# A change to a kernel

A Trainium2 kernel in Tile. Each change is traced through the code before it is run; then its result is given, and at the end why.

## The inputs

From the reference program:

~~~python
kernel_name = 'mk_flamingo_gated_d4_seqx_r4_a2a067'
~~~

The reference program's inputs, by name, type and shape:

~~~text
x: float32 [16, 128, 256]
ctx_1024: float32 [16, 128, 256]
fside_Bx1xSxS2_0: float32 [16, 1, 128, 128]
mask_BxSxS2_bk0: bool [16, 128, 128]
mask_BxS2_bk0: bool [16, 128]
g_xattn: float32 [4]
g_ffn: float32 [4]
L0_xattn_Wq: float32 [256, 256]
L0_xattn_bq: float32 [256]
L0_xattn_Wk: float32 [256, 256]
L0_xattn_bk: float32 [256]
L0_xattn_Wv: float32 [256, 256]
L0_xattn_bv: float32 [256]
L0_xattn_Wo: float32 [256, 256]
L0_xattn_bo: float32 [256]
L0_ffn_router_w: float32 [8, 256]
L0_ffn_gate_w: float32 [8, 704, 256]
L0_ffn_up_w: float32 [8, 704, 256]
L0_ffn_down_w: float32 [8, 256, 704]
L1_xattn_Wq: float32 [256, 256]
L1_xattn_bq: float32 [256]
L1_xattn_Wk: float32 [256, 256]
L1_xattn_bk: float32 [256]
L1_xattn_Wv: float32 [256, 256]
L1_xattn_bv: float32 [256]
L1_xattn_Wout: float32 [256, 256]
L1_xattn_bout: float32 [256]
L1_ffn_gate_w: float32 [8, 256]
L1_ffn_gate_bias: float32 [8]
L1_ffn_w1: float32 [8, 512, 256]
L1_ffn_w2: float32 [8, 256, 512]
L1_ffn_w3: float32 [8, 512, 256]
L1_ffn_sw1: float32 [512, 256]
L1_ffn_sw2: float32 [256, 512]
L1_ffn_sw3: float32 [512, 256]
L2_xattn_Wq: float32 [256, 256]
L2_xattn_bq: float32 [256]
L2_xattn_Wk: float32 [256, 256]
L2_xattn_bk: float32 [256]
L2_xattn_Wv: float32 [256, 256]
L2_xattn_bv: float32 [256]
L2_xattn_Wo: float32 [256, 256]
L2_xattn_bo: float32 [256]
L2_ffn_phi_w: float32 [2048, 256]
L2_ffn_phi_b: float32 [2048]
L2_ffn_expert_w: float32 [64, 256, 256]
L2_ffn_expert_b: float32 [64, 256]
L3_xattn_W_Q: float32 [256, 1024]
L3_xattn_W_K: float32 [256, 1024]
L3_xattn_W_V: float32 [256, 1024]
L3_xattn_W_O: float32 [1024, 256]
L3_ffn_Wq: float32 [256, 512]
L3_ffn_bq: float32 [512]
L3_ffn_bn_gamma: float32 [64]
L3_ffn_bn_beta: float32 [64]
L3_ffn_sub_key0: float32 [32, 32]
L3_ffn_sub_key1: float32 [32, 32]
L3_ffn_expert_down: float32 [256, 256]
L3_ffn_expert_up: float32 [256, 256]
~~~

## The kernel

This version passes the check below. Parts that the changes do not touch are left out, as marked.

~~~python
from contextlib import ExitStack
import numpy as np
import concourse.bacc as bacc
import concourse.bass as bass
import concourse.tile as tile
from concourse import mybir
from concourse._compat import with_exitstack
from concourse.bass_utils import run_bass_kernel_spmd
from concourse.masks import make_identity
F32 = mybir.dt.float32
I32 = mybir.dt.int32
BF16 = mybir.dt.bfloat16
AF = mybir.ActivationFunctionType
ALU = mybir.AluOpType
AX = mybir.AxisListType
P = 128
B, S, D = 16, 128, 256
NH = 16
NG, GT = 4, 512
ENGINES = {mybir.EngineType.PE, mybir.EngineType.Activation, mybir.EngineType.DVE, mybir.EngineType.Pool}
HUGE = 2.0 ** 100
SENT = -1.0e30
FOUND = 1.0e30
WSLOT = 4352
NBLK0 = B * S // P + 7
NBLK1 = 2 * B * S // P + 7
FEW0 = B * S // P + 4
FEW1 = 2 * B * S // P + 4
@with_exitstack
def flamingo_gated(ctx: ExitStack, tc: tile.TileContext, a, out):
    nc = tc.nc
    const = ctx.enter_context(tc.tile_pool(name="const", bufs=1))
    resid = ctx.enter_context(tc.tile_pool(name="resid", bufs=1))
    xtp = ctx.enter_context(tc.tile_pool(name="xtp", bufs=4))
    wp = ctx.enter_context(tc.tile_pool(name="wp", bufs=4))
    small = ctx.enter_context(tc.tile_pool(name="small", bufs=6))
    row = ctx.enter_context(tc.tile_pool(name="row", bufs=4))
    psum = ctx.enter_context(tc.tile_pool(name="psum", bufs=8, space=bass.MemoryType.PSUM))
    def bank(name):
        return psum.tile([P, 512], F32, tag="ps", name=name)
    def broadcast(ap, n):
        return ap.rearrange("(o n) -> o n", o=1).to_broadcast([P, n])
    xb = [resid.tile([P, D], F32, tag=f"x{b}", name=f"x{b}") for b in range(B)]
    def load_x(b):
        nc.sync.dma_start(out=xb[b], in_=a["x"][b])
    for b in range(2):
        load_x(b)
    gates = const.tile([P, 8], F32, name="gates")
# ... lines 49 to 51 left out
    def gate_x(layer):
        return gates[:, layer : layer + 1]
    def gate_f(layer):
        return gates[:, 4 + layer : 5 + layer]
    ident = const.tile([P, P], F32, name="ident")
    make_identity(nc, ident)
    nhalf = const.tile([P, 1], F32, name="nhalf")
    nc.gpsimd.memset(nhalf, -0.5)
    ones = const.tile([P, P], F32, name="ones")
    nc.gpsimd.memset(ones, 1.0)
    before = const.tile([P, P], F32, name="before")
# ... lines 63 to 65 left out
    def counting(n, step, name):
        i = const.tile([P, n], I32, name=f"{name}i")
        nc.gpsimd.iota(i, pattern=[[step, n]], base=0, channel_multiplier=0)
        f = const.tile([P, n], F32, name=name)
        nc.vector.tensor_copy(f, i)
        return f
    count = counting(P, 1, "count")
    steps = counting(16, P, "steps")
    tiles = counting(2 * B, P, "tiles")
    parti = const.tile([P, 1], I32, name="parti")
    nc.gpsimd.iota(parti, pattern=[[0, 1]], base=0, channel_multiplier=1)
    part = const.tile([P, 1], F32, name="part")
    nc.vector.tensor_copy(part, parti)
    pari = const.tile([P, 1], I32, name="pari")
    nc.vector.tensor_scalar(pari, parti, 4, 1, ALU.arith_shift_right, ALU.bitwise_and)
    parity = const.tile([P, 2], F32, name="parity")
    nc.vector.tensor_copy(parity[:, 1:2], pari)
    nc.vector.tensor_scalar(parity[:, 0:1], parity[:, 1:2], -1.0, 1.0, ALU.mult, ALU.add)
    part1 = const.tile([P, 1], F32, name="part1")
    nc.vector.tensor_scalar(part1, part, 1.0, None, ALU.add)
    sparei = const.tile([P, NBLK1], I32, name="sparei")
    nc.gpsimd.iota(sparei, pattern=[[P, NBLK1]], base=2 * B * S + 1, channel_multiplier=1)
    spare = const.tile([P, NBLK1], F32, name="spare")
# ... lines 89 to 92 left out
    def load_slot(src, cols, name, queue=nc.sync):
        t = wp.tile([P, WSLOT], F32, tag="w", name=name)
        queue.dma_start(out=t[:, 0:cols], in_=src)
        return t
    aw = {}
    def load_attention(layer):
        t = wp.tile([P, WSLOT], F32, tag="w", name=f"aw{layer}")
# ... lines 100 to 123 left out
        for n, at in enumerate((3600, 0)):
# ... lines 125 to 136 left out
    ctxp = ctx.enter_context(tc.tile_pool(name="ctxp", bufs=2))
    ctxT = {}
    def load_context(g):
        t = ctxp.tile([P, 2, GT], F32, tag="ctxT", name="ctxT")
        nc.sync.dma_start(out=t, in_=a["ctxT"][:, :, g * GT : (g + 1) * GT])
        ctxT[g] = t
# ... lines 143 to 147 left out
    def rsqrt(dst, src, eps):
        n = src.shape[-1]
        ve = small.tile([P, n], F32, tag=f"ve{n}", name="ve")
        nc.gpsimd.tensor_scalar(ve, src, eps, 1.0, ALU.add, ALU.mult)
        nc.gpsimd.tensor_tensor(dst, ve, nhalf.to_broadcast([P, n]), ALU.pow)
    def mean_rstd(src, eps=1e-5):
        st = small.tile([P, 6], F32, tag="st", name="st")
        nc.vector.bn_stats(out=st, in_=src)
        mv = small.tile([P, 2], F32, tag="mv", name="mv")
        nc.vector.bn_aggr(out=mv, in_=st)
        rs = small.tile([P, 1], F32, tag="rs", name="rs")
        rsqrt(rs, mv[:, 1:2], eps)
        return mv, rs
    def transposed(src, dst):
        pt = bank("pt")
        for c in range(2):
            nc.tensor.transpose(pt[:, c * P : (c + 1) * P], src[:, c * P : (c + 1) * P], ident)
        nc.scalar.copy(dst, pt[:, 0:256].rearrange("p (c t) -> p c t", c=2))
    class Norm:
        def __init__(self, into, keep=None, store=None):
            self.into, self.keep, self.store = into, keep, store
            self.known, self.rows = {}, {}
        def stats(self, b):
            self.known[b] = mean_rstd(xb[b])
        def apply(self, b):
            mv, rs = self.known.pop(b)
            xn = self.keep[b] if self.keep is not None else row.tile([P, D], F32, tag="xn", name="xn")
            nc.vector.tensor_scalar(xn, xb[b], mv[:, 0:1], rs, ALU.subtract, ALU.mult)
            if self.store is not None:
                nc.sync.dma_start(out=self.store[b * S : (b + 1) * S, :], in_=xn)
            self.rows[b] = xn
        def turn(self, b):
            transposed(self.rows.pop(b), self.into(b))
        def whole(self, b):
            self.stats(b)
            self.apply(b)
            self.turn(b)
    def in_groups(tiles, n, make):
        def into(b):
            if b % n == 0:
                tiles[b // n] = make()
            return tiles[b // n][:, :, b % n * S : (b % n + 1) * S]
        return into
    def add_gated(b, ps, gate):
        nc.vector.scalar_tensor_tensor(xb[b], ps, gate, xb[b], ALU.mult, ALU.add)
    def pipeline(n, *stages):
        for t in range(n + len(stages) - 1):
            for k, stage in enumerate(stages):
                if 0 <= t - k < n:
                    stage(t - k)
    def xattn64(layer, wqk, wvo, bias, after=()):
        G = 2
# ... lines 200 to 203 left out
        with ExitStack() as es:
            gp = es.enter_context(tc.tile_pool(name=f"qkv{layer}", bufs=2))
            ap = es.enter_context(tc.tile_pool(name=f"att{layer}", bufs=2))
            kTs, qTs, vs, xnTs, probs, oTs = {}, {}, {}, {}, {}, {}
            def keys(g, c):
                if c == 0:
                    if g + 1 < NG:
                        load_context(g + 1)
                    kTs[g] = wp.tile([P, WSLOT], F32, tag="w", name="kT")[:, 0:4096].rearrange("p (c t) -> p c t", c=8)
                pk = bank("pk")
                for k in range(2):
                    nc.tensor.matmul(
                        pk, lhsT=wk[:, k, c * P : (c + 1) * P], rhs=ctxT[g][:, k, :], start=(k == 0), stop=(k == 1)
                    )
                nc.scalar.copy(kTs[g][:, c, :], pk)
            def queries(g, c):
                if c == 0:
                    qTs[g] = gp.tile([P, 8, gt], F32, tag="qT", name="qT")
                pq = bank("pq")
                for i in range(2):
                    for k in range(2):
                        nc.tensor.matmul(
                            pq[:, i * gt : (i + 1) * gt], lhsT=wq[:, k, (c + i) * P : (c + i + 1) * P],
                            rhs=xnTs[g][:, k, :], start=(k == 0), stop=(k == 1),
                        )
                nc.scalar.copy(qTs[g][:, c : c + 2, :], pq.rearrange("p (c t) -> p c t", c=2))
            def value_rows(b, n):
                if n == 0:
                    vs[b] = gp.tile([P, NH * 64], F32, tag="v", name="v", bufs=3)
                pv = bank("pv")
                for k in range(2):
                    nc.tensor.matmul(
                        pv, lhsT=ctxT[b // 4][:, k, b % 4 * S : (b % 4 + 1) * S], rhs=wv[:, k, n * 512 : (n + 1) * 512],
                        start=(k == 0), stop=(k == 1),
                    )
                nc.vector.tensor_copy(vs[b][:, n * 512 : (n + 1) * 512], pv)
            norm = Norm(in_groups(xnTs, G, lambda: gp.tile([P, 2, gt], F32, tag="xqT", name="xqT"))).whole
            def scores(b, half):
# ... lines 242 to 254 left out
                for j in range(2):
                    e = ap.tile([P, 4, S], F32, tag="e", name="e", bufs=8)
# ... lines 257 to 259 left out
                    mx = small.tile([P, 4], F32, tag="mx", name="mx")
# ... lines 261 to 264 left out
            def normalise(b):
                for e in probs[b][1].values():
                    rec = small.tile([P, 4], F32, tag="rec", name="rec")
                    nc.vector.tensor_reduce(rec, e, AX.X, ALU.add)
                    nc.vector.reciprocal(rec, rec)
                    nc.gpsimd.tensor_tensor(e, e, rec.unsqueeze(2).to_broadcast([P, 4, S]), ALU.mult)
            def turn(b, half):
                tiles = probs[b][1]
                for j in range(2):
                    e = tiles[half, j]
                    pe = bank("pe")
                    for c in range(4):
                        nc.tensor.transpose(pe[:, c * P : (c + 1) * P], e[:, c, :], ident)
                    eT = ap.tile([P, 4, S], F32, tag="eT", name="eT", bufs=6)
                    nc.scalar.copy(eT, pe.rearrange("p (c q) -> p c q", c=4))
                    tiles[half, j] = eT
            def values(b, half):
                if half == 0:
                    oTs[b] = ap.tile([P, 8, S], F32, tag="oT", name="oT")
# ... lines 284 to 293 left out
            def output(b):
                oT = oTs.pop(b)
                po = bank("po")
                for k in range(8):
                    nc.tensor.matmul(po[:, 0:D], lhsT=oT[:, k, :], rhs=wo[:, k, :], start=(k == 0), stop=(k == 7))
                add_gated(b, po[:, 0:D], gate_x(layer))
            for t in range(B + 7 + len(after)):
                for half in range(2):
# ... lines 302 to 309 left out
                    if 0 <= t - 3 < B:
                        value_rows(t - 3, half)
                    if half == 0 and t < B:
                        norm(t)
                    if 0 <= t - 5 < B:
# ... lines 315 to 322 left out
    def xattn16(layer, bias=None, after=None, joining=None):
        w = aw[layer]
        G = 2
        gt = G * S
        after, logits, choose = after
        with ExitStack() as es:
            gp = es.enter_context(tc.tile_pool(name=f"qkv{layer}", bufs=2))
            ap = es.enter_context(tc.tile_pool(name=f"att{layer}", bufs=2))
            wq, wk, wo, bq, bk, tgbo = (w[k] for k in ("wq", "wk", "wo", "bq", "bk", "tgbo"))
            vbuf = []
            for n in range(3):
                v = gp.tile([P, 8, 48], F32, tag=f"v{n}", name="v", bufs=1)
# ... lines 335 to 337 left out
            def keys(g):
                b = g * G
                cT = ctxT[b // 4][:, :, b % 4 * S : (b % 4 + G) * S]
                kT = gp.tile([P, 2, 2, gt], F32, tag="kT", name="kT", bufs=3)
# ... lines 342 to 355 left out
            def value_rows(b):
# ... lines 357 to 366 left out
                )
                if b % 4 == 3 and (b // 4 + 2 <= NG or layer < 2):
                    load_context((b // 4 + 2) % NG)
            def queries(g):
                qT = gp.tile([P, 2, gt], F32, tag="qT", name="qT")
# ... lines 372 to 384 left out
            def fetch(b):
                src, picks, _ = joining
                joined[b] = []
                for i in range(picks):
                    y = gp.tile([P, D], F32, tag=f"got{i}", name=f"got{i}", bufs=4)
                    r0 = (i * B + b) * S
                    nc.sync.dma_start(out=y, in_=src[r0 : r0 + S, :])
                    joined[b].append(y)
            def join(b):
                if b + 3 < B:
                    fetch(b + 3)
                for i, y in enumerate(joined.pop(b)):
                    add_gated(b, y, joining[2](i, b))
            norm = Norm(in_groups(xnTs, G, lambda: gp.tile([P, 2, gt], F32, tag="xqT", name="xqT")))
            def output_bias(b):
                nc.gpsimd.tensor_tensor(xb[b], xb[b], tgbo, ALU.add)
            def scores(b):
# ... lines 402 to 411 left out
                mx = small.tile([P, NH], F32, tag="mx16", name="mx", bufs=3)
                scored[b] = [], mx
                for j in range(4):
                    sc = banks[j].rearrange("p (c k) -> p c k", c=4)
                    if bias is None:
                        nc.vector.tensor_reduce(mx[:, 4 * j : 4 * j + 4], sc, AX.X, ALU.max, negate=True)
                    else:
                        e = ap.tile([P, 4, S], F32, tag="e", name="e", bufs=12)
# ... lines 420 to 427 left out
            def exps(b):
                tiles, mx = scored.pop(b)
                sums[b] = small.tile([P, NH], F32, tag="sums", name="sums", bufs=3)
                probs[b] = []
                for j, sc in enumerate(tiles):
                    e = sc
                    if bias is None:
                        e = ap.tile([P, 4, S], F32, tag="e", name="e", bufs=8)
# ... lines 436 to 442 left out
            def normalise(b):
                rec = sums.pop(b)
                nc.vector.reciprocal(rec, rec)
                if bias is not None:
                    nc.vector.tensor_scalar(rec, rec, added.pop(b)[1], None, ALU.mult)
                for j, e in enumerate(probs[b]):
                    r = rec[:, 4 * j : 4 * j + 4].unsqueeze(2).to_broadcast([P, 4, S])
                    nc.gpsimd.tensor_tensor(e, e, r, ALU.mult)
            def turn(b):
                for j, e in enumerate(probs[b]):
                    pe = bank("pe")
                    for c in range(4):
                        nc.tensor.transpose(pe[:, c * P : (c + 1) * P], e[:, c, :], ident)
                    eT = ap.tile([P, 4, S], F32, tag="eT", name="eT", bufs=8)
                    if bias is None and j % 2 == 0:
                        nc.vector.tensor_copy(eT, pe.rearrange("p (c q) -> p c q", c=4))
                    else:
                        nc.scalar.copy(eT, pe.rearrange("p (c q) -> p c q", c=4))
                    probs[b][j] = eT
            def values(b):
# ... lines 463 to 472 left out
                oT = ap.tile([P, 2, S], F32, tag="oT", name="oT")
                nc.scalar.copy(oT, av[:, 0:256].rearrange("p (c t) -> p c t", c=2))
                heads[b] = oT
            def output(b):
                oT = heads.pop(b)
                outs[b] = bank("po")
                for k in range(2):
                    nc.tensor.matmul(outs[b][:, 0:D], lhsT=oT[:, k, :], rhs=wo[:, k, :], start=(k == 0), stop=(k == 1))
            def add(b):
                add_gated(b, outs.pop(b)[:, 0:D], gate_x(layer))
            added = {}
            bias_load = bias_make = None
            if bias is not None:
                bias_load, make = bias
                def bias_make(b):
                    added[b] = make(b)
            sign = 1.0 if bias is None else -1.0
            if joining is not None:
                for b in range(3):
                    fetch(b)
            stages = (
# ... lines 494 to 496 left out
                (7, add),
                (0, join if joining is not None else None),
                (0, norm.stats),
                (7, after.stats),
# ... lines 501 to 514 left out
            with tc.manual_schedule(engines=ENGINES):
                for t in range(-1, B + 9):
                    for lag, stage in stages:
                        if stage == value_rows:
                            if t % 2 and (t + 1) // 2 < B // G:
                                keys((t + 1) // 2)
                            if t % 2 == 0 and 0 < t // 2 <= B // G:
                                queries(t // 2 - 1)
                        if stage is not None and 0 <= t - lag < B:
                            stage(t - lag)
    def norm_stage(keep=None):
        xnT = {}
        return Norm(in_groups(xnT, 4, lambda: xtp.tile([P, 2, GT], F32, tag="xnT", name="xnT")), keep), xnT
    def pick_mask(pool, vals, best, k, mask):
        top = pool.tile([P, 8], F32, tag="top", name="top")
        nc.vector.memset(top, SENT)
        nc.vector.tensor_copy(top[:, 0:k], best[:, 0:k])
        rep = pool.tile([P, 16], F32, tag="rep", name="rep")
        nc.vector.match_replace(out=rep, in_to_replace=top, in_values=vals, imm_value=FOUND)
        nc.vector.tensor_scalar(mask, rep[:, 0:8], FOUND, None, ALU.is_equal)
    class Routing:
        def __init__(self, layer, pool, npicks, nblk, wr):
            self.layer, self.pool, self.nblk, self.wr = layer, pool, nblk, wr
            self.masks = [pool.tile([P, B, 8], F32, tag=f"mask{i}", name=f"mask{i}") for i in range(npicks)]
            self.all = self.masks[0]
            if npicks > 1:
                self.all = pool.tile([P, B, 8], F32, name="maskall")
            self.cum = pool.tile([P, B + 1, 8], F32, name="cum")
            nc.gpsimd.memset(self.cum[:, 0, :], 0.0)
        def logits(self, b, xT):
            pr = bank("pr")
            for k in range(2):
                nc.tensor.matmul(pr[:, 0:8], lhsT=xT[:, k, :], rhs=self.wr[:, k, :], start=(k == 0), stop=(k == 1))
            return pr[:, 0:8]
        def choose(self, b, vals):
            best = self.pool.tile([P, 8], F32, tag="best", name="best", bufs=2)
            nc.vector.max(out=best, in_=vals)
            pick_mask(self.pool, vals, best, 1, self.masks[0][:, b, :])
            if len(self.masks) > 1:
                pick_mask(self.pool, vals, best, 2, self.all[:, b, :])
                nc.vector.tensor_tensor(self.masks[1][:, b, :], self.all[:, b, :], self.masks[0][:, b, :], ALU.subtract)
            nc.vector.tensor_tensor(self.cum[:, b + 1, :], self.cum[:, b, :], self.all[:, b, :], ALU.add)
        def solve(self):
            nblk, cum = self.nblk, self.cum
            with tc.tile_pool(name=f"solve{self.layer}", bufs=1) as pool:
                self.fill(pool, nblk, cum)
        def fill(self, pool, nblk, cum):
            pn = bank("pn")
# ... lines 563 to 571 left out
            over = pool.tile([P, 8, 16], F32, name="over")
            ends = []
            for i in range(4):
                t = pool.tile([P, 16], F32, tag=f"ends{i}", name=f"ends{i}")
# ... lines 576 to 587 left out
            place = pool.tile([P, B, 8], F32, name="place")
# ... lines 589 to 593 left out
            at = pool.tile([P, n, B], F32, name="at")
            for i, m in enumerate(self.masks):
                own = pool.tile([P, B, 8], F32, tag="own", name="own")
                nc.vector.tensor_tensor(own, place, m, ALU.mult)
                nc.vector.tensor_reduce(at[:, i, :], own, AX.X, ALU.add)
            ati = pool.tile([P, n * B], I32, name="ati")
            nc.vector.tensor_copy(ati, at.rearrange("p n b -> p (n b)"))
            blki = pool.tile([P, n * B], I32, name="blki")
            nc.vector.tensor_scalar(blki, ati, 7, None, ALU.arith_shift_right)
            rowi = pool.tile([P, n * B], I32, name="rowi")
            nc.vector.tensor_scalar(rowi, ati, P - 1, None, ALU.bitwise_and)
            blk = pool.tile([P, n * B], F32, name="blk")
            nc.vector.tensor_copy(blk, blki)
            row = pool.tile([P, n * B], F32, name="row")
            nc.vector.tensor_copy(row, rowi)
            inblk = pool.tile([P, n * B, nblk], F32, name="inblk")
            nc.vector.tensor_tensor(
                inblk, blk.unsqueeze(2).to_broadcast([P, n * B, nblk]),
                count[:, 0:nblk].unsqueeze(1).to_broadcast([P, n * B, nblk]), ALU.is_equal,
            )
            high = pool.tile([P, n * B, nblk], BF16, name="high")
            nc.vector.tensor_tensor(
                high, inblk, tiles[:, 0 : n * B].unsqueeze(2).to_broadcast([P, n * B, nblk]), ALU.mult
            )
            low = pool.tile([P, n * B, nblk], BF16, name="low")
            nc.vector.tensor_scalar(low, inblk, part1, None, ALU.mult)
            found = bank("found")
            for i in range(n * B):
                hot = pool.tile([P, P], BF16, tag="hot", name="hot", bufs=4)
                nc.vector.tensor_scalar(hot, count, row[:, i : i + 1], None, ALU.is_equal)
                for k, t in enumerate((high, low)):
                    nc.tensor.matmul(
                        found[:, 0:nblk], lhsT=hot, rhs=t[:, i, :],
                        start=(i == 0 and k == 0), stop=(i == n * B - 1 and k == 1),
                    )
            tok = pool.tile([P, nblk], I32, name="tok")
            nc.vector.tensor_scalar(tok, found[:, 0:nblk], -1.0, None, ALU.add)
            self.source = self.pool.tile([P, nblk], I32, name="source")
            nc.vector.tensor_scalar(self.source, tok, B * S - 1, None, ALU.bitwise_and)
            idle = pool.tile([P, nblk], F32, name="idle")
            nc.vector.scalar_tensor_tensor(idle, found[:, 0:nblk], 0.0, spare[:, 0:nblk], ALU.is_equal, ALU.mult)
            self.target = self.pool.tile([P, nblk], I32, name="target")
            nc.vector.tensor_tensor(self.target, tok, idle, ALU.add)
            past = pool.tile([P, nblk, 8], F32, name="past")
            nc.vector.tensor_tensor(
                past, end[:, 8:16].unsqueeze(1).to_broadcast([P, nblk, 8]),
                count[:, 0:nblk].unsqueeze(2).to_broadcast([P, nblk, 8]), ALU.is_le,
            )
            expert = pool.tile([P, nblk], F32, name="expert")
            nc.vector.tensor_reduce(expert, past, AX.X, ALU.add)
            nc.vector.tensor_scalar(expert, expert, 7.0, float(P), ALU.min, ALU.mult)
            self.rows = self.pool.tile([P, nblk], I32, name="rows")
            nc.vector.tensor_scalar(self.rows, expert, part, None, ALU.add)
            self.used = self.pool.tile([P, 1], I32, name="used")
            nc.vector.tensor_copy(self.used, end[:, 15:16])
    def sorted_experts(routing, src, inter, few, lead=None):
        layer, nblk = routing.layer, routing.nblk
        nic = (inter + P - 1) // P
        width = 4 * inter + nic * D
        table = src.rearrange("e p c -> (e p) c")
        cuts = [(i0, min(256, inter - i0)) for i0 in range(0, inter, 256)]
        with ExitStack() as es:
            mp = es.enter_context(tc.tile_pool(name=f"moe{layer}", bufs=2))
            weights, tokens, hidden, hiddenT = {}, {}, {}, {}
            def fetch(out, of, rows, j):
                nc.gpsimd.indirect_dma_start(
                    out=out, out_offset=None, in_=of,
                    in_offset=bass.IndirectOffsetOnAxis(ap=rows[:, j : j + 1], axis=0),
                )
            def load(j):
                load_weights(j)
                load_tokens(j)
            def load_weights(j):
                w = wp.tile([P, WSLOT], F32, tag="w", name=f"we{layer}")
                fetch(w[:, 0:width], table, routing.rows, j)
                weights[j] = w
            def load_tokens(j):
                xr = mp.tile([P, D], F32, tag="xr", name="xr", bufs=5)
                fetch(xr, normed[layer], routing.source, j)
                tokens[j] = xr
            def turn_tokens(j):
                xT = mp.tile([P, 2, P], F32, tag="xT", name="xT")
                transposed(tokens[j], xT)
                tokens[j] = xT
            def gate_up(j, cut):
                i0, m = cut
                wgu = weights[j][:, 0 : 4 * inter].rearrange("p (g c i) -> p c g i", g=2, c=2)
                if i0 == 0:
                    hidden[j] = mp.tile([P, inter], F32, tag="h", name="h")
                pg = bank("pg")
                for k in range(2):
                    nc.tensor.matmul(
                        pg[:, 0 : 2 * m].rearrange("p (g i) -> p g i", g=2), lhsT=tokens[j][:, k, :],
                        rhs=wgu[:, k, :, i0 : i0 + m], start=(k == 0), stop=(k == 1),
                    )
                sg = mp.tile([P, 256], F32, tag="sg", name="sg", bufs=3)
                nc.scalar.activation(sg[:, 0:m], pg[:, 0:m], AF.Silu)
                nc.vector.tensor_tensor(hidden[j][:, i0 : i0 + m], sg[:, 0:m], pg[:, m : 2 * m], ALU.mult)
            def turn_hidden(j):
                h = hidden.pop(j)
                hT = mp.tile([P, nic, P], F32, tag="hT", name="hT")
                for c0 in range(0, nic, 4):
# ... lines 696 to 704 left out
                    if full < n:
                        nc.vector.tensor_copy(hT[0:m, c0 + full, :], pt[0:m, full * P : n * P])
                hiddenT[j] = hT
            def down(j):
                wd = weights.pop(j)[:, 4 * inter : width].rearrange("p (c d) -> p c d", c=nic)
                hT = hiddenT.pop(j)
                pd = bank("pd")
                for ic in range(nic):
                    m = min(P, inter - ic * P)
                    nc.tensor.matmul(
                        pd[:, 0:D], lhsT=hT[0:m, ic, :], rhs=wd[0:m, ic, :], start=(ic == 0), stop=(ic == nic - 1)
                    )
                y = mp.tile([P, D], F32, tag="y", name="y", bufs=3)
                nc.vector.tensor_copy(y, pd[:, 0:D])
                i = nc.gpsimd.indirect_dma_start(
                    out=results[layer], in_=y, in_offset=None,
                    out_offset=bass.IndirectOffsetOnAxis(ap=routing.target[:, j : j + 1], axis=0),
                )
                tc.declare_no_dep(i.ins, group=f"results{layer}", reason="each row of results is written once")
                tc.add_to_no_dep_group(f"results{layer}", i.ins)
            def blocks(first, last, ahead):
                for t in range(first - 1, last + 1):
                    if ahead == 3 and first + 3 <= t + 3 < last:
                        load(t + 3)
                    if first <= t < last:
                        gate_up(t, cuts[0])
                    if first <= t - 1 < last:
                        turn_hidden(t - 1)
                    if first <= t + 1 < last:
                        turn_tokens(t + 1)
                    if first <= t < last:
                        for cut in cuts[1:]:
                            gate_up(t, cut)
                    if first <= t - 1 < last:
                        down(t - 1)
                    if ahead == 2 and first + 2 <= t + 1 < last:
                        load_weights(t + 1)
            for j in range(1):
                load(j)
            if lead is not None:
                lead()
            used = nc.values_load(routing.used[0:1, 0:1], min_val=1, max_val=nblk, skip_runtime_bounds_check_because="x")
            with tc.If(used > few):
                for j in range(few, nblk):
                    if j < few + 2:
                        load_weights(j)
                    load_tokens(j)
                blocks(few, nblk, 2)
            for j in range(1,3): load(j)
            blocks(0, few, 3)
    def shared_expert(t, inter, xnT, gate):
        nic = inter // P
        wgu = t[:, 0 : 4 * inter].rearrange("p (g c i) -> p g c i", g=2, c=2)
        wd = t[:, 4 * inter : 4 * inter + nic * D].rearrange("p (c d) -> p c d", c=nic)
        with tc.tile_pool(name="shared", bufs=2) as mp:
            hTs = {}
            def gate_up(g):
                hTs[g] = mp.tile([P, nic, GT], F32, tag="hT", name="hT")
                for ic in range(nic):
                    ps = [bank("pg"), bank("pu")]
                    for i in range(2):
                        for k in range(2):
                            nc.tensor.matmul(
                                ps[i], lhsT=wgu[:, i, k, ic * P : (ic + 1) * P], rhs=xnT[g][:, k, :],
                                start=(k == 0), stop=(k == 1),
                            )
                    sg = mp.tile([P, GT], F32, tag="sg", name="sg", bufs=3)
                    nc.scalar.activation(sg, ps[0], AF.Silu)
                    nc.vector.tensor_tensor(hTs[g][:, ic, :], sg, ps[1], ALU.mult)
            def down(g):
                hT = hTs.pop(g)
                for i in range(4):
                    pd = bank("pd")
                    for ic in range(nic):
                        nc.tensor.matmul(
                            pd[:, 0:D], lhsT=hT[:, ic, i * S : (i + 1) * S], rhs=wd[:, ic, :],
                            start=(ic == 0), stop=(ic == nic - 1),
                        )
                    add_gated(4 * g + i, pd[:, 0:D], gate)
            pipeline(NG, gate_up, down)
    def attention_ffn0():
        with tc.tile_pool(name="r0", bufs=1) as rp:
            wr = rp.tile([P, 2, 8], F32, name="wr0")
            nc.sync.dma_start(out=wr, in_=a["rw0"])
            routing = Routing(0, rp, 1, NBLK0, wr)
            vals = [rp.tile([P, 16], F32, tag=f"lg{i}", name=f"lg{i}") for i in range(2)]
# ... lines 791 to 793 left out
            def into(b):
                turned[b] = rp.tile([P, 2, P], F32, tag="rT", name="rT", bufs=2)
                return turned[b]
            def logits(b):
                nc.vector.tensor_copy(vals[b % 2][:, 0:8], routing.logits(b, turned.pop(b)))
            def choose(b):
                routing.choose(b, vals[b % 2])
            attention0((Norm(into, store=normed[0]), logits, choose))
            routing.solve()
            sorted_experts(routing, a["we0"], 704, FEW0)
        return results[0], 1, lambda i, b: gate_f(0)
    def attention_ffn1(joining):
        with tc.tile_pool(name="r1", bufs=1) as rp:
            wr = rp.tile([P, 2, 8], F32, name="wr1")
            nc.sync.dma_start(out=wr, in_=a["rw1"])
            gb = rp.tile([P, 8], F32, name="gb1")
            nc.sync.dma_start(out=gb, in_=broadcast(a["gb1"], 8))
            routing = Routing(1, rp, 2, NBLK1, wr)
            vals = [rp.tile([P, 16], F32, tag=f"lg{i}", name=f"lg{i}") for i in range(2)]
            for t in vals:
                nc.gpsimd.memset(t, SENT)
            weights = [const.tile([P, B], F32, tag=f"wt{i}", name=f"wt{i}") for i in range(2)]
            xnT = {}
            into = in_groups(xnT, 4, lambda: xtp.tile([P, 2, GT], F32, tag="xnT", name="xnT"))
            known = {}
            def logits(b):
                pr = routing.logits(b, xnT[b // 4][:, :, b % 4 * S : (b % 4 + 1) * S])
                red = small.tile([P, 1], F32, tag="red1", name="red")
                nc.vector.tensor_reduce(red, pr, AX.X, ALU.max, negate=True)
                lg = small.tile([P, 8], F32, tag="lg1", name="lg")
                tot = small.tile([P, 1], F32, tag="tot1", name="tot")
                nc.scalar.activation(lg, pr, AF.Exp, bias=red, accum_out=tot)
                known[b] = lg, tot
            def choose(b):
                lg, tot = known.pop(b)
                nc.vector.reciprocal(tot, tot)
                nc.vector.scalar_tensor_tensor(vals[b % 2][:, 0:8], lg, tot, gb, ALU.mult, ALU.add)
                nc.vector.tensor_tensor(tot, tot, gate_f(1), ALU.mult)
                routing.choose(b, vals[b % 2])
                for t, m in zip(weights, routing.masks):
                    own = small.tile([P, 8], F32, tag="own1", name="own")
                    nc.vector.scalar_tensor_tensor(own, lg, tot, m[:, b, :], ALU.mult, ALU.mult)
                    nc.vector.tensor_reduce(t[:, b : b + 1], own, AX.X, ALU.add)
# ... lines 837 to 839 left out
            def shared():
                shared_expert(ws, 512, xnT, gate_f(1))
            sorted_experts(routing, a["we1"][0:8], 512, FEW1, shared)
        return results[1], 2, lambda i, b: weights[i][:, b : b + 1]
    def attention_ffn2(joining):
        with ExitStack() as es:
            kept = es.enter_context(ExitStack())
            kp = kept.enter_context(tc.tile_pool(name="keep", bufs=1))
            keep = [kp.tile([P, D], F32, tag=f"k{b}", name=f"k{b}") for b in range(B)]
            norm, xnT = norm_stage(keep)
            attention2((norm, None, None), joining)
            yp = es.enter_context(tc.tile_pool(name="soft", bufs=1))
            pb = yp.tile([P, 2048], F32, name="phib")
            nc.sync.dma_start(out=pb, in_=broadcast(a["phib"], 2048))
            phi = load_slot(a["phi"], 4096, "phi")[:, 0:4096].rearrange("p (c n) -> p c n", c=2)
            yt = [yp.tile([P, 2, D], F32, tag=f"yt{c}", name=f"yt{c}") for c in range(8)]
            top = yp.tile([P, B, 2, 32], F32, name="top")
            xtT, ews, ebs, xs, xsT = {}, {}, {}, {}, {}
            def load_experts(n):
                ews[n] = load_slot(a["ew2"][n], 4096, f"ew{n}")[:, 0:4096].rearrange("p (e c d) -> p e c d", e=8, c=2)
            def slots_norm(n, dp):
                for m in range(0 if n == 0 else n + 2, min(8, n + 3)):
                    load_experts(m)
                ebs[n] = dp.tile([P, 2, D], F32, tag="eb", name="eb", bufs=2)
# ... lines 864 to 875 left out
                t = dp.tile([P, 2, D], F32, tag="xs", name="xs", bufs=2)
                nc.vector.tensor_scalar(t, pt.rearrange("p (i d) -> p i d", i=2), -33000.0, 65000.0, ALU.max, ALU.min)
                mv = small.tile([P, 2, 2], F32, tag="mv2", name="mv2")
                for i in range(2):
                    st = small.tile([P, 6], F32, tag="st", name="st")
                    nc.vector.bn_stats(out=st, in_=t[:, i, :])
                    nc.vector.bn_aggr(out=mv[:, i, :], in_=st)
                rs = small.tile([P, 2], F32, tag="rs2", name="rs2")
                rsqrt(rs, mv[:, :, 1], 1e-5)
                nm = small.tile([P, 2], F32, tag="nm2", name="nm2")
# ... lines 886 to 889 left out
            def slots_turn(n, dp):
                x = xs.pop(n)
                pt = bank("pt")
                for i in range(2):
                    for k in range(2):
                        c = 2 * i + k
                        nc.tensor.transpose(pt[:, c * P : (c + 1) * P], x[:, i, k * P : (k + 1) * P], ident)
                t = dp.tile([P, 4, P], F32, tag="xsT", name="xsT", bufs=2)
                nc.scalar.copy(t, pt.rearrange("p (c t) -> p c t", c=4))
                xsT[n] = t
            def slots_expert(n, dp):
                t = xsT.pop(n)
                py = bank("py")
                for i in range(2):
                    for k in range(2):
                        for j in range(4):
                            nc.tensor.matmul(
                                py[32 * j : 32 * (j + 1), i * D : (i + 1) * D],
                                lhsT=t[:, 2 * i + k, 32 * j : 32 * (j + 1)],
                                rhs=ews[n][:, 4 * i + j, k, :], start=(k == 0), stop=(k == 1),
                            )
                nc.vector.tensor_tensor(yt[n], py.rearrange("p (i d) -> p i d", i=2), ebs.pop(n), ALU.add)
            slots = (slots_norm, slots_turn, slots_expert)
            cws = {}
            def fetch(n):
                cw = wp.tile([P, WSLOT], F32, tag="w", name="cw")[:, 0:4096].rearrange("p (i m) -> p i m", i=2)
                nc.sync.dma_start(out=cw, in_=spill[2 * n : 2 * n + 2].rearrange("i p m -> p i m"))
                for i in range(2):
                    cws[2 * n + i] = cw[:, i, :]
            with ExitStack() as es2:
                dp = es2.enter_context(tc.tile_pool(name="disp", bufs=3))
                acc, ds = {}, {}
                def dispatch(u):
                    hf, b = divmod(u, B)
                    lg = dp.tile([P, 1024], F32, tag="lg", name="lg", bufs=2)
# ... lines 925 to 935 left out
                    red = dp.tile([P, 32], F32, tag="red", name="red")
                    nc.vector.tensor_reduce(red, lv, AX.X, ALU.max)
                    d = dp.tile([P, 1024], F32, tag="d", name="d")
# ... lines 939 to 942 left out
                    tot = dp.tile([P, 32], F32, tag="tot", name="tot")
# ... lines 944 to 947 left out
                def gather(u):
# ... lines 949 to 958 left out
                    if b == B - 1:
                        xtT[hf] = dp.tile([P, 2, 1024], F32, tag="xtT", name="xtT", bufs=1)
# ... lines 961 to 973 left out
            with tc.tile_pool(name="comb", bufs=3) as cp:
                cTs, pos = {}, {}
                def combine(b):
                    cw = cws[b]
                    cv = cw.rearrange("t (n p) -> t n p", p=32)
                    red = cp.tile([P, 32], F32, tag="red", name="red")
# ... lines 980 to 984 left out
                    tot = cp.tile([P, 32], F32, tag="tot", name="tot")
# ... lines 986 to 988 left out
                def turn(u):
                    b, q = divmod(u, 4)
                    pt = bank("pt")
                    for c in range(4):
                        nc.tensor.transpose(
                            pt[:, c * P : (c + 1) * P], cws[b][:, (4 * q + c) * P : (4 * q + c + 1) * P], ident
                        )
                    cTs[u] = cp.tile([P, 4, S], F32, tag="cT", name="cT", bufs=5)
                    nc.scalar.copy(cTs[u], pt.rearrange("p (c t) -> p c t", c=4))
                def spread(u):
                    b, q = divmod(u, 4)
                    if q == 0:
                        pos[b] = bank("po")
                    cT = cTs.pop(u)
                    for c in range(4):
                        nc.tensor.matmul(
                            pos[b][:, 0:D], lhsT=cT[:, c, :], rhs=yt[2 * q + c // 2][:, c % 2, :],
                            start=(q == 0 and c == 0), stop=(q == 3 and c == 3),
                        )
                    if q == 3:
                        add_gated(b, pos.pop(b)[:, 0:D], gate_f(2))
# ... lines 1010 to 1012 left out
                for u in range(4 * B + 2):
                    b, q = divmod(u, 4)
                    if q == 0:
                        if b % 2 == 0 and b + 4 < B:
                            fetch(b // 2 + 2)
                        if b + 2 < B:
# ... lines 1019 to 1023 left out
    def attention_ffn3():
        norm, xnT = norm_stage()
        attention3(after=[norm.whole])
        with ExitStack() as es:
            kp = es.enter_context(tc.tile_pool(name="pk", bufs=1))
            pp = es.enter_context(tc.tile_pool(name="pw", bufs=2))
# ... lines 1030 to 1033 left out
            par = kp.tile([P, 6], F32, name="par")
            nc.sync.dma_start(out=par, in_=a["par3"])
            key = kp.tile([P, 32], F32, name="key")
            nc.sync.dma_start(out=key, in_=a["keys3"])
            havg = kp.tile([P, P], F32, name="havg")
# ... lines 1039 to 1044 left out
            blk = kp.tile([P, 4], F32, name="blk")
# ... lines 1046 to 1048 left out
            half = kp.tile([P, 1], F32, name="half")
            nc.gpsimd.memset(half, 0.5)
            def inv_norm(dst, sumsq, n):
                nc.gpsimd.tensor_tensor(dst, sumsq, half.to_broadcast([P, n]), ALU.pow)
                nc.vector.tensor_scalar(dst, dst, 1e-12, None, ALU.max)
                nc.vector.reciprocal(dst, dst)
            k2 = kp.tile([P, 32], F32, name="k2")
            nc.vector.tensor_tensor(k2, key, key, ALU.mult)
            kn = kp.tile([P, 1], F32, name="kn")
            nc.vector.tensor_reduce(kn, k2, AX.X, ALU.add)
            inv_norm(kn, kn, 1)
            kd = kp.tile([P, P], F32, name="kd")
# ... lines 1061 to 1064 left out
            kdT = kp.tile([P, P], F32, name="kdT")
# ... lines 1066 to 1068 left out
            stats = kp.tile([P, 4, NG, 6], F32, name="stats")
            qT = []
            for g in range(NG):
                q = kp.tile([P, 4, GT], F32, tag=f"q{g}", name=f"q{g}")
# ... lines 1073 to 1081 left out
            mv = kp.tile([P, 4, 2], F32, name="mv3")
# ... lines 1083 to 1085 left out
            for b in range(B):
# ... lines 1087 to 1092 left out
                t = kp.tile([P, D], F32, tag=f"eh{b}", name="eh")
                nc.scalar.activation(t, pe[:, 0:D], AF.Gelu)
                eh.append(t)
            def head_mean(dst, src):
                s = kp.tile([P, 1], F32, tag="hs", name="hs")
                nc.vector.tensor_reduce(s, src, AX.X, ALU.add)
                pm = bank("pm")
                nc.tensor.matmul(pm[:, 0:1], lhsT=havg, rhs=s, start=True, stop=True)
                nc.vector.tensor_copy(dst, pm[:, 0:1])
            mean = kp.tile([P, 1], F32, name="mean")
            head_mean(mean, mv[:, :, 0])
            dev = kp.tile([P, 4], F32, name="dev")
# ... lines 1105 to 1107 left out
            var = kp.tile([P, 1], F32, name="var")
            head_mean(var, dev)
            gain = kp.tile([P, 1], F32, name="gain")
            rsqrt(gain, var, 1e-5)
            nc.vector.tensor_tensor(gain, gain, par[:, 4:5], ALU.mult)
            shift = kp.tile([P, 1], F32, name="shift")
            nc.vector.tensor_tensor(shift, mean, gain, ALU.mult)
            nc.vector.tensor_tensor(shift, par[:, 5:6], shift, ALU.subtract)
            scored = [kp.tile([P, 16, 36], F32, tag=f"sc{i}", name=f"sc{i}") for i in range(3)]
# ... lines 1117 to 1119 left out
            def score(b):
                q = qT[b // 4][:, :, (b % 4) * S : (b % 4 + 1) * S]
                both = ctxp.tile([P, 2, 4, S], F32, tag="ctxT", name="both")
# ... lines 1123 to 1128 left out
                rn = pp.tile([P, 16], F32, tag="rn", name="rn", bufs=3)
# ... lines 1130 to 1138 left out
            def pick(b):
                rn, sc = norms.pop(b), raw.pop(b)
                nc.vector.reciprocal(rn, rn)
                w = pp.tile([P, 16, 32], F32, tag="wgt", name="wgt", bufs=3)
                for h in range(16):
                    nc.scalar.activation(w[:, h, :], sc[:, h, 0:32], AF.Exp, scale=rn[:, h : h + 1])
                best = pp.tile([P, 16, 8], F32, tag="best", name="best")
# ... lines 1146 to 1148 left out
                rep = pp.tile([P, 16, 36], F32, tag="rep", name="rep", bufs=1)
# ... lines 1150 to 1154 left out
                tot = pp.tile([P, 16], F32, tag="tot", name="tot")
# ... lines 1156 to 1159 left out
                both = pp.tile([P, 8], F32, tag="both", name="both")
                nc.vector.tensor_tensor(both, tv[:, :, 0], tv[:, :, 1], ALU.mult)
                w0 = pp.tile([P, 8, 8], F32, tag="w0", name="w0")
                nc.vector.tensor_tensor(w0, wv[:, :, 0, 0:8], both.unsqueeze(2).to_broadcast([P, 8, 8]), ALU.mult)
                far = pp.tile([P, 8], F32, tag="far", name="far")
                nc.vector.tensor_reduce(far, wv[:, :, 0, 8:32], AX.X, ALU.add)
                nc.vector.tensor_tensor(far, far, tv[:, :, 0], ALU.mult)
                rest = pp.tile([P, 1], F32, tag="rest", name="rest", bufs=3)
                nc.vector.tensor_reduce(rest, far, AX.X, ALU.add)
                pr = pp.tile([P, 8, 8, 32], F32, tag="pr", name="pr")
# ... lines 1170 to 1174 left out
            def mix(b):
                pr, rest = picked.pop(b)
                we = bank("we")
                for h in range(8):
                    nc.tensor.matmul(
                        we[:, 0:D], lhsT=ident, rhs=pr[:, h].rearrange("p i k -> p (i k)"), start=(h == 0), stop=(h == 7)
                    )
                    if h == 0:
                        nc.tensor.matmul(we[:, D - 1 : D], lhsT=ident, rhs=rest, start=False, stop=False)
                ew = pp.tile([P, D], F32, tag="ew", name="ew")
                nc.vector.tensor_tensor(ew, eh[b], we[:, 0:D], ALU.mult)
                mixed[b] = ew
            def apply(b):
                eT = pp.tile([P, 2, P], F32, tag="eT", name="eT")
                transposed(mixed.pop(b), eT)
                po = bank("po")
                for k in range(2):
                    nc.tensor.matmul(po[:, 0:D], lhsT=eT[:, k, :], rhs=wu[:, k, :], start=(k == 0), stop=(k == 1))
                add_gated(b, po[:, 0:D], gate_f(3))
                nc.sync.dma_start(out=out[b], in_=xb[b])
# ... lines 1195 to 1203 left out
    def attention1(after, joining):
        load_attention(1)
        with tc.tile_pool(name="rel", bufs=3) as rp:
            loaded = {}
            def load(b):
                m = rp.tile([P, S], a["mask"].dtype, tag="m", name="m")
                nc.sync.dma_start(out=m, in_=a["mask"][b])
                r = rp.tile([P, S], F32, tag="r", name="r")
                nc.sync.dma_start(out=r, in_=a["rel"][b])
                loaded[b] = m, r
            def make(b):
                m, r = loaded.pop(b)
                mf = rp.tile([P, S], F32, tag="mf", name="mf")
                nc.gpsimd.tensor_scalar(mf, m, -1.0, HUGE, ALU.add, ALU.mult)
                f = rp.tile([P, 1], F32, tag="f", name="f")
                nc.vector.tensor_reduce(f, mf, AX.X, ALU.max)
                nc.vector.tensor_scalar(f, f, -1.0, None, ALU.is_ge)
                nc.vector.scalar_tensor_tensor(r, r, 0.25, mf, ALU.mult, ALU.add)
                return r, f
            xattn16(1, (load, make), after, joining)
    def attention3(after):
        wa = load_slot(a["wqk3"], 4096, "wqk3", nc.gpsimd)
        wb = load_slot(a["wvo3"], 4096, "wvo3", nc.gpsimd)
        with tc.tile_pool(name="kpm", bufs=1) as rp:
            m = rp.tile([P, B, S], a["mask_k"].dtype, name="mk")
            nc.sync.dma_start(out=m, in_=a["mask_k"].unsqueeze(0).to_broadcast([P, B, S]))
            def bias(b):
                mf = rp.tile([P, S], F32, tag="mf", name="mf", bufs=2)
                nc.vector.tensor_scalar(mf, m[:, b, :], -HUGE, None, ALU.mult)
                return mf
            xattn64(3, wa, wb, bias, after)
    def attention0(after):
        xattn16(0, after=after)
    def attention2(after, joining):
        load_attention(2)
        xattn16(2, after=after, joining=joining)
    attention_ffn2(attention_ffn1(attention_ffn0()))
    attention_ffn3()
def _rows(w, c):
    n = w.shape[-1]
    return w.reshape(*w.shape[:-2], c, P, n).swapaxes(-3, -2).reshape(*w.shape[:-2], P, c * n)
def _head_slots(w):
    o = np.zeros((*w.shape[:-1], NH, 32), w.dtype)
    o[..., 0:16] = w.reshape(*w.shape[:-1], NH, 16)
    return o.reshape(*w.shape[:-1], NH * 32)
def _attention(wq, bq, wk, bk, wv, wo):
    return np.concatenate(
        [
            _rows(_head_slots(wq), 2), _rows(_head_slots(wk), 2), _rows(wv, 2), _rows(_head_slots(wo.T).T, 4),
            _head_slots(bq).reshape(4, P).T, _head_slots(bk).reshape(4, P).T,
        ],
        axis=-1,
    )
def _experts(gate, up, down):
    inter = gate.shape[1]
    nic = -(-inter // P)
    d = np.zeros((down.shape[0], nic * P, down.shape[1]), down.dtype)
    d[:, :inter] = down.swapaxes(1, 2)
    return np.concatenate([_rows(gate.swapaxes(1, 2), 2), _rows(up.swapaxes(1, 2), 2), _rows(d, nic)], axis=-1)
def layout(i):
# ... lines 1264 to 1267 left out
    arrays = dict(
# ... lines 1269 to 1271 left out
        ctxT=i["ctx_1024"].reshape(B * S, 2, P).transpose(2, 1, 0),
# ... lines 1273 to 1298 left out
        par3=np.concatenate(
            [
                i["L3_ffn_bq"].reshape(4, P).T,
                np.tile(i["L3_ffn_bn_gamma"], 2)[:, None], np.tile(i["L3_ffn_bn_beta"], 2)[:, None],
# ... lines 1303 to 1308 left out
def kernel(**inputs):
    arrays = {f"in_{k}": v for k, v in layout(inputs).items()}
    nc = bacc.Bacc("TRN2", target_bir_lowering=False, num_devices=1)
    args = {
        k[3:]: nc.dram_tensor(k, v.shape, mybir.dt.from_np(v.dtype), kind="ExternalInput").ap()
        for k, v in arrays.items()
    }
    out = nc.dram_tensor("out_x", (B, S, D), F32, kind="ExternalOutput").ap()
    with tile.TileContext(nc) as tc:
        flamingo_gated(tc, args, out)
    r = run_bass_kernel_spmd(nc, [arrays], core_ids=[0])
    return r.results[0]["out_x"]
~~~

## The check

Each version is built for the chip and then run in the instruction-level simulator with its race detector on. The run must end, and the outputs must be finite and agree with the reference within bounds. A version can fail by a data race, a semaphore race, a deadlock, NaN or inf, wrong values, a read of memory that it has not written, or a refusal by the build. The simulator fills memory that was never written with NaN and refuses most reads of bytes that still belong to an earlier tile. Tile gives a tile its slot at its first write; tiles of one tag take their slots in the order in which the code first writes them, while other ready work may be reordered; a deadlock over slots is found when the kernel is built.

## Change 1, to the kernel above

~~~diff
--- before.py
+++ after.py
@@ -24,8 +24,8 @@
 WSLOT = 4352
 NBLK0 = B * S // P + 7
 NBLK1 = 2 * B * S // P + 7
-FEW0 = B * S // P + 4
-FEW1 = 2 * B * S // P + 4
+FEW0 = B * S // P + 2
+FEW1 = 2 * B * S // P + 2
 @with_exitstack
 def flamingo_gated(ctx: ExitStack, tc: tile.TileContext, a, out):
     nc = tc.nc
@@ -654,7 +654,7 @@
         cuts = [(i0, min(256, inter - i0)) for i0 in range(0, inter, 256)]
         with ExitStack() as es:
             mp = es.enter_context(tc.tile_pool(name=f"moe{layer}", bufs=2))
-            weights, tokens, hidden, hiddenT = {}, {}, {}, {}
+            weights, again, tokens, hidden, hiddenT = {}, {}, {}, {}, {}
             def fetch(out, of, rows, j):
                 nc.gpsimd.indirect_dma_start(
                     out=out, out_offset=None, in_=of,
@@ -664,7 +664,9 @@
                 load_weights(j)
                 load_tokens(j)
             def load_weights(j):
-                w = wp.tile([P, WSLOT], F32, tag="w", name=f"we{layer}")
+                w = again.get(j)
+                if w is None:
+                    w = wp.tile([P, WSLOT], F32, tag="w", name=f"we{layer}")
                 fetch(w[:, 0:width], table, routing.rows, j)
                 weights[j] = w
             def load_tokens(j):
@@ -737,20 +739,23 @@
                             gate_up(t, cut)
                     if first <= t - 1 < last:
                         down(t - 1)
-                    if ahead == 2 and first + 2 <= t + 1 < last:
-                        load_weights(t + 1)
-            for j in range(1):
+                    if ahead < 3 and first + 2 <= t + 2 - 1 < last:
+                        load_weights(t + 2 - 1)
+            for j in range(4 - 2):
                 load(j)
             if lead is not None:
                 lead()
             used = nc.values_load(routing.used[0:1, 0:1], min_val=1, max_val=nblk, skip_runtime_bounds_check_because="x")
             with tc.If(used > few):
                 for j in range(few, nblk):
-                    if j < few + 2:
-                        load_weights(j)
                     load_tokens(j)
+                for j in range(few, few + 2):
+                    load_weights(j)
+                for j in range(few, nblk - 2):
+                    again[j + 2] = weights[few + (j - few) % 2]
                 blocks(few, nblk, 2)
-            for j in range(1,3): load(j)
+            for j in range(4 - 2, 3):
+                load(j)
             blocks(0, few, 3)
     def shared_expert(t, inter, xnT, gate):
         nic = inter // P
~~~

### Trace

1. The diff, in order.
 - `FEW0` goes from 20 to 18 and `FEW1` from 36 to 34. `NBLK0` = 23 and `NBLK1` = 39 stay, so the conditional part grows from 3 blocks to 5.
 - A dict `again` is added. `load_weights` takes its tile from it if block j is present, else a new tile of tag "w" (`wp`, 4 slots).
 - In `blocks`, `ahead == 2` becomes `ahead < 3`, and `t + 1` is written `t + 2 - 1`.
 - `range(1)` becomes `range(4 - 2)`: blocks 0 and 1 are loaded before `lead` and the If. Tags "w" and "xr" (5 slots).
 - In the If, all `load_tokens` come first, then two `load_weights`, then `again` is filled.
 - After the If, `range(1,3)` becomes `range(4 - 2, 3)`: only block 2.

2. Coverage of blocks, layer 0. The If handles 18..22 when `used > 18`; `blocks(0, 18, 3)` handles 0..17. With `used` = 18 the used blocks are 0..17, all covered; with 19 or more the If runs to 22. Layer 1: If 34..38, main 0..33. The columns of `routing.source`, `rows` and `target` number `nblk`, so index 22 or 38 is in bounds. The target rows of idle blocks come from `spare`, sized by `NBLK1`, unchanged. The left-out lines of `fill` compute `end`; the change does not alter its meaning.

3. Rewritten expressions. `blocks` is called with 2 and 3 only, so `ahead < 3` equals `ahead == 2`. `t + 2 - 1` equals t + 1. Main loop: t = 0 issues load(3), t = 1 load(4), and t = 14 load(17). With 0 and 1 loaded early and 2 after the If, each of 0..17 is loaded once.

4. `again`, layer 0. `range(18, 21)` gives j = 18, 19, 20: again[20] = weights[18], again[21] = weights[19], again[22] = weights[18]. At that moment `weights` holds 0, 1, 18, 19, so the lookups exist. `down` pops from `weights` later, but `again` keeps the handle.

5. Is a weight tile overwritten while still needed?
 - At t = 19: gate_up(19), down(18), then load_weights(20) into 18's tile. The last reader of block 18 is `down(18)`, earlier in code. The write after those reads is on the same tile, so Tile records the dependency.
 - At t = 20: gate_up(20) reads the new bytes, down(19), then load 21 into 19's tile.
 - At t = 21: gate_up(21), down(20), then load 22 into 18's tile.
 - At t = 22: gate_up(22), down(21); at t = 23: down(22).
 Every reader sees its own block, and each fetch rewrites columns 0:width, the whole part read. In the main loop `again.get(j)` is asked for j up to 17, while its keys start at 20, so fresh tiles result. Layer 1 creates its own dict.

6. Slots of tag "w". Before the If: 0 and 1. In the If: 18 and 19, making 4 of 4; 20..22 take none. After it, 18 and 19 are finished, block 2 takes one, load(3) another, and load(4) at t = 1 waits for down(0), which is earlier than load(5) and not dependent on 4. In layer 1 `ws` is also held during `lead`: ws, 0 and 1 are three. Its last reader is in `shared_expert`, before the If, so its slot can serve there. The lines around loading `ws` are left out.

7. Slots of tag "xr", bufs=5. Blocks 0 and 1 hold two, and their readers `turn_tokens(0)` and `turn_tokens(1)` stand after the If. In the If five more are wanted: 18, 19, 20 fill the remaining three. Does 21 wait for ever? Blocks 0 and 1 cannot free anything for it, so one of 18..20 must. The reader of 18 is `turn_tokens(18)` at t = 17: it needs the loaded tile, a PSUM bank, the constant `ident` and an "xT" tile, and no weights and no token 21. Its transposes free 18's slot.

8. Token 22 needs the next slot. The reader of 19 is `turn_tokens(19)` at t = 18, after `gate_up(18, cuts[0])` in code. That gate_up wants weights 18, whose fetch is written after the token loads. In strict code order on the Pool queue this would be a cycle: fetch 22 ahead of fetch weights 18, gate_up(18) ahead of the transposes of 19. Among these fetches Tile fixes only the order of first writes within one tag; weights 18 has tag "w" with a free slot and is ready, so it may be placed ahead of token 21 or 22. This move breaks the cycle.

9. Must the slot be the oldest one, by rotation? In `xattn64`, `wa` and `wb` hold two "w" slots throughout while `keys` creates four `kT` tiles of the same tag. Rotation would send the third to `wa`'s slot, whose weights are needed until the last group. Slots therefore come from a free pool. Recycling inside the If is also needed by "xT" and "h", with 2 slots and several blocks. Tokens 21 and 22 can thus take the slots of 18 and 19.

10. Data already in flight. A recycled "xr" slot is rewritten by an indirect DMA after the transposes that read it. The Trainium skill (DMA: Bandwidth & Descriptors) says queue placement does not order dependent DMAs and a completion wait is needed; Tile adds such waits from the tile history, for fetch 20 into 18's weights too. Readers of 0 and 1 after the If read tiles that keep their slots through it.

11. Other rings of `mp` in the If with 5 blocks: "h" 2, "xT" 2, "hT" 2, "y" 3, "sg" 3. `gate_up` of 19 needs the second "h"; that of 20 needs the first, freed by turn_hidden(18) at t = 19. Result "y" of 21 waits for the scatter of 18, already issued. The lines left out of `turn_hidden` are unchanged. The scatters stay in the no-dependency group and write distinct rows, since `target` is unchanged.

12. Weighing. The forecast is a pass. The riskiest new access is the first write of `xr` for the fourth and fifth conditional blocks, with seven tiles asked of five slots; it is closed by `turn_tokens(first)` and `turn_tokens(first + 1)` inside the If, which depend on neither. The remaining doubt is a slot deadlock at build if ready work were not moved past the blocked fetches.

Verdict before the run: it passes the check (chance of passing: 60 in 100).

### Result

The version deadlocked.

~~~text
DeadlockException: Deadlock detected!
Tile ctxT_4639 (needed by I-4640, InstDMACopy from kernel.py::141) is waiting for a slot of tag 'ctxT' (without tag= or offset=, a tile's tag is its name) of pool 'ctxp' (bufs=2); all of that tag's slots are held by ctxT_1788, ctxT_2326.
Tile xr_2805 (needed by I-2804, BassTileConditionalBlock from kernel.py::749) is waiting for a slot of tag 'xr' (without tag= or offset=, a tile's tag is its name) of pool 'moe0' (bufs=5); only 2 of that tag's slots are held (by xr_2785, xr_2793), but this control-flow block can't start until as many are free as its body uses.
If the tiles on a line above must be live at the same time, raise bufs= for their tag or give some of them another tag.
  line 1322, in kernel: with tile.TileContext(nc) as tc:
~~~

## Trying a fix

The `xr` line of the message names the fault: the conditional block I-2804 cannot start until as many `xr` slots are free as its body uses. Of `bufs=5`, `xr_2785` and `xr_2793` are held, so three are free. Those are tokens 0 and 1, whose readers stand in `blocks(0, few, 3)` after the If. The body now writes five, tokens 18 to 22: 2 + 5 = 7. Before the change it was 1 + 3 = 4; `FEW0` and `range(4 - 2)` set it off. The `ctxT` line probably follows, its holders' readers coming later. Steps 7 to 9 recycled inside a block that must be admitted whole. Layer 1 has the same count. Tag "w" needs 2 + 2 = 4 of 4. The repair must supply two `xr` slots; more `bufs` keeps both early loads and the five conditional blocks.

~~~diff
--- before.py
+++ after.py
@@ -671,5 +671,5 @@
                 weights[j] = w
             def load_tokens(j):
-                xr = mp.tile([P, D], F32, tag="xr", name="xr", bufs=5)
+                xr = mp.tile([P, D], F32, tag="xr", name="xr", bufs=7)
                 fetch(xr, normed[layer], routing.source, j)
                 tokens[j] = xr
~~~

Seven slots hold tokens 0 and 1 beside the five of the body, in both layers. The cost is 2 KiB per partition; the printed `moe` and `shared` tiles stay below those of the attention pools, closed earlier in the same scope, so space should suffice. Tag "w" is exactly full in layer 0, and in layer 1 it also needs `ws` released after `lead`. A fault hidden there, or in left-out lines, is the remaining risk, and looks small. Chance of passing: 87 in 100.

The patched version passed the check.

The pass confirms that seven `xr` slots admit both conditional blocks, and that SBUF space and tag "w" suffice; the run was in the simulator, not on a chip. It does not show that seven is the least number that builds. The patch cures the fault for the check and adds no order. It gives up 2 KiB per partition and no part of the change. That `ws` holds a "w" slot rests on left-out lines.

## Why change 1 failed

`tc.If` is scheduled as one discrete unit, and the message adds the rule that decides the case: its slots must be free before it starts. A slot that the body itself would recycle later does not count as free at entry, and a slot whose reader must follow the block cannot become free in time; here the transposes of `turn_tokens(0)` and `turn_tokens(1)` must, since they first write PSUM tiles of tag "ps", a tag that the body first writes earlier in code.

The kernel before the change kept within this rule: only block 0 was loaded ahead of the If, and with `FEW0` = 20 the body loaded three tokens. Tag "w" stays within it after the change because `again` reuses two tiles for the later blocks.

On a chip. The build stops while the instructions are being ordered, so no program exists and nothing reaches a chip.

The trace in hindsight. Step 7 went wrong. It asked the right question with the right numbers, two held and five wanted of five, then closed it with "Its transposes free 18's slot". That assumes that the body may start with three free slots and recycle inside; whether the If is admitted at all was not checked. Step 9's "Slots therefore come from a free pool" is compatible with the result, but its conclusion that tokens 21 and 22 "can thus take the slots of 18 and 19" is false with five slots, since the block never starts. Step 8's worry about fetch order inside the body is beside the point, and step 12 called the access closed by readers inside the If. Steps 2 to 5 hold.

To carry over. When a change preloads tiles before a `tc.If` or enlarges its body, add the slots held across the block by readers written after it to the slots the body takes per tag, and compare the sum with `bufs`. Do not credit recycling inside the body for tiles that are all loaded at its top.
